# Regrouping of the sequences for the routed-expert sort in the attention plus mixture-of-experts kernel

A Trainium2 kernel in raw Bass, reviewed for correctness before it was run.

## The reference

~~~python
import numpy as np
import jax
import jax.numpy as jnp
def _softmax(x, axis=-1):
    return jax.nn.softmax(x, axis=axis)
def _gelu(x):
    return jax.nn.gelu(x, approximate=True)
def _silu(x):
    return jax.nn.silu(x)
def _sigmoid(x):
    return jax.nn.sigmoid(x)
def _layernorm(x, axis=-1, eps=1e-05):
    m = jnp.mean(x, axis=axis, keepdims=True)
    v = jnp.var(x, axis=axis, keepdims=True)
    return (x - m) / jnp.sqrt(v + eps)
def _scatter_add(tgt, idx, src, axis=0):
    return tgt.at[idx].add(src)
def _segment_sum(src, seg, n):
    return jax.ops.segment_sum(src, seg, n)
kernel_name = 'mk_seq_postln_d1_jaxref_r8_7b682f'
def setup_inputs(seed: int=0):
    np.random.seed(seed)
    _w = jnp.asarray
    def _L0_attn_setup():
        import jax, jax.numpy as jnp
        import numpy as np
        D_MODEL = 128
        NUM_HEADS = 16
        D_K = D_MODEL // NUM_HEADS
        ROPE_THETA = 10000.0
        def _apply_rope(t):
            S, dk = (t.shape[-2], t.shape[-1])
            inv_freq = 1.0 / ROPE_THETA ** (jnp.arange(0, dk, 2) / dk)
            angles = jnp.outer(jnp.arange(S), inv_freq)
            cos = jnp.repeat(jnp.cos(angles), 2, axis=-1).astype(t.dtype)
            sin = jnp.repeat(jnp.sin(angles), 2, axis=-1).astype(t.dtype)
            t_even = t[..., 0::2]
            t_odd = t[..., 1::2]
            t_rot = jnp.stack([-t_odd, t_even], axis=-1).reshape(t.shape)
            return t * cos + t_rot * sin
        key = jax.random.key(seed)
        kx, kq, kk, kv, ko = jax.random.split(key, 5)
        B, S = (4, 256)
        std = (2.0 / (D_MODEL + D_MODEL)) ** 0.5
        def w(k):
            return jax.random.truncated_normal(k, -3.0, 3.0, (D_MODEL, D_MODEL), jnp.float32) * std
        return {'x': jax.random.normal(kx, (B, S, D_MODEL), jnp.float32), 'Wq': w(kq), 'Wk': w(kk), 'Wv': w(kv), 'Wo': w(ko)}
    _L0_attn_in = _L0_attn_setup()
    def _L0_ffn_setup():
        import jax, jax.numpy as jnp
        import numpy as np
        D, H, E, K, S = (128, 256, 8, 2, 1)
        B, L = (4, 256)
        key = jax.random.key(seed)
        ks = jax.random.split(key, 9)
        std = 0.02
        return {'x': jax.random.normal(ks[0], (B, L, D), dtype=jnp.float32), 'router_w': jax.random.normal(ks[1], (E, D), dtype=jnp.float32) * std, 'experts_bias': jnp.zeros((E,), dtype=jnp.float32), 'w1': jax.random.normal(ks[2], (E, D, H), dtype=jnp.float32) * std, 'w3': jax.random.normal(ks[3], (E, D, H), dtype=jnp.float32) * std, 'w2': jax.random.normal(ks[4], (E, H, D), dtype=jnp.float32) * std, 'sw1': jax.random.normal(ks[5], (S, D, H), dtype=jnp.float32) * std, 'sw3': jax.random.normal(ks[6], (S, D, H), dtype=jnp.float32) * std, 'sw2': jax.random.normal(ks[7], (S, H, D), dtype=jnp.float32) * std}
    _L0_ffn_in = _L0_ffn_setup()
    _d = {'L0_attn_x': _L0_attn_in['x'], 'L0_attn_Wq': _L0_attn_in['Wq'], 'L0_attn_Wk': _L0_attn_in['Wk'], 'L0_attn_Wv': _L0_attn_in['Wv'], 'L0_attn_Wo': _L0_attn_in['Wo'], 'L0_ffn_router_w': _L0_ffn_in['router_w'], 'L0_ffn_experts_bias': _L0_ffn_in['experts_bias'], 'L0_ffn_w1': _L0_ffn_in['w1'], 'L0_ffn_w3': _L0_ffn_in['w3'], 'L0_ffn_w2': _L0_ffn_in['w2'], 'L0_ffn_sw1': _L0_ffn_in['sw1'], 'L0_ffn_sw3': _L0_ffn_in['sw3'], 'L0_ffn_sw2': _L0_ffn_in['sw2']}
    _x0 = _d['L0_attn_x']
    _d['L0_attn_x'] = jax.random.normal(jax.random.fold_in(jax.random.key(seed), 1), (8, 512, 128), dtype=_x0.dtype)
    del _x0
    return _d
def reference(L0_attn_x, L0_attn_Wq, L0_attn_Wk, L0_attn_Wv, L0_attn_Wo, L0_ffn_router_w, L0_ffn_experts_bias, L0_ffn_w1, L0_ffn_w3, L0_ffn_w2, L0_ffn_sw1, L0_ffn_sw3, L0_ffn_sw2):
    def _L0_attn_ref(x, Wq, Wk, Wv, Wo):
        import jax, jax.numpy as jnp
        import numpy as np
        D_MODEL = 128
        NUM_HEADS = 16
        D_K = D_MODEL // NUM_HEADS
        ROPE_THETA = 10000.0
        def _apply_rope(t):
            S, dk = (t.shape[-2], t.shape[-1])
            inv_freq = 1.0 / ROPE_THETA ** (jnp.arange(0, dk, 2) / dk)
            angles = jnp.outer(jnp.arange(S), inv_freq)
            cos = jnp.repeat(jnp.cos(angles), 2, axis=-1).astype(t.dtype)
            sin = jnp.repeat(jnp.sin(angles), 2, axis=-1).astype(t.dtype)
            t_even = t[..., 0::2]
            t_odd = t[..., 1::2]
            t_rot = jnp.stack([-t_odd, t_even], axis=-1).reshape(t.shape)
            return t * cos + t_rot * sin
        B, S, D = x.shape
        H, dk = (NUM_HEADS, D_K)
        q = jnp.einsum('bsi,io->bso', x, Wq).reshape(B, S, H, dk).swapaxes(1, 2)
        k = jnp.einsum('bsi,io->bso', x, Wk).reshape(B, S, H, dk).swapaxes(1, 2)
        v = jnp.einsum('bsi,io->bso', x, Wv).reshape(B, S, H, dk).swapaxes(1, 2)
        q = _apply_rope(q)
        k = _apply_rope(k)
        scores = jnp.einsum('bhqd,bhkd->bhqk', q, k) / dk ** 0.5
        causal = jnp.tril(jnp.ones((S, S), dtype=bool))
        scores = jnp.where(causal, scores, -jnp.inf)
        attn = jax.nn.softmax(scores, axis=-1)
        out = jnp.einsum('bhqk,bhkd->bhqd', attn, v)
        out = out.swapaxes(1, 2).reshape(B, S, D)
        return jnp.einsum('bsi,io->bso', out, Wo)
    def _L0_ffn_ref(x, router_w, experts_bias, w1, w3, w2, sw1, sw3, sw2):
        import jax, jax.numpy as jnp
        import numpy as np
        D, H, E, K, S = (128, 256, 8, 2, 1)
        B, L = (4, 256)
        b, l, d = x.shape
        xf = x.reshape(-1, d)
        sg = jnp.einsum('td,sdh->tsh', xf, sw1)
        su = jnp.einsum('td,sdh->tsh', xf, sw3)
        shared_out = jnp.einsum('tsh,shd->td', jax.nn.silu(sg) * su, sw2)
        logits = xf @ router_w.T + experts_bias
        rw, sel = jax.lax.top_k(logits, K)
        rw = jax.nn.softmax(rw.astype(jnp.float32), axis=-1).astype(x.dtype)
        cw = (jax.nn.one_hot(sel, E, dtype=x.dtype) * rw[..., None]).sum(axis=1)
        g = jnp.einsum('td,edh->teh', xf, w1)
        u = jnp.einsum('td,edh->teh', xf, w3)
        eo = jax.nn.silu(g) * u
        moe_out = jnp.einsum('te,teh,ehd->td', cw, eo, w2)
        return (moe_out + shared_out).reshape(b, l, d)
    x = L0_attn_x
    x = _layernorm(x + _L0_attn_ref(x, L0_attn_Wq, L0_attn_Wk, L0_attn_Wv, L0_attn_Wo), axis=-1)
    x = _layernorm(x + _L0_ffn_ref(x, L0_ffn_router_w, L0_ffn_experts_bias, L0_ffn_w1, L0_ffn_w3, L0_ffn_w2, L0_ffn_sw1, L0_ffn_sw3, L0_ffn_sw2), axis=-1)
    return x
_drawn_inputs = setup_inputs
def setup_inputs(seed=0):
    import zlib
    import numpy as np
    out = dict(_drawn_inputs(seed))
    spreads = {'L0_ffn_experts_bias': (0.0, 0.8)}
    factors = {'L0_ffn_router_w': 8.0,
     'L0_ffn_w1': 8.0,
     'L0_ffn_w3': 8.0,
     'L0_ffn_w2': 8.0,
     'L0_ffn_sw1': 6.965,
     'L0_ffn_sw3': 6.879,
     'L0_ffn_sw2': 6.885}
    for name, (base, spread) in spreads.items():
        noise = np.random.default_rng([zlib.crc32(name.encode()), seed]).standard_normal(out[name].shape)
        drawn = base * np.exp(spread * noise) if base else spread * noise
        out[name] = jnp.asarray(drawn.astype(out[name].dtype))
    for name, factor in factors.items():
        out[name] = (out[name] * factor).astype(out[name].dtype)
    return out
~~~

## The kernel before

This version passed the check below.

Parts that the change does not touch are left out, as marked.

~~~python
from contextlib import ExitStack
import numpy as np
import concourse.bass as bass
from concourse import mybir
ALU = mybir.AluOpType
ACT = mybir.ActivationFunctionType
F32 = mybir.dt.float32
BF16 = mybir.dt.bfloat16
I32 = mybir.dt.int32
U32 = mybir.dt.uint32
AX_X = mybir.AxisListType.X
P = 128
NEG = -3.0e38
EPS = 1e-5
TWO_ONES = float(np.array([0x3F803F80], np.uint32).view(np.float32)[0])
SLOTS = [(0, 0), (0, 1), (1, 0), (1, 1), (0, 2), (2, 0)]
SORTED = [[0, 1], [2, 3], [4, 5], [6], [7]]
VALUES_AT, V_AT = 2.51, 3.53
PREVIOUS = [(3.03, "heads_T", 0), (4.64, "norm", 0), (5.05, "heads_T", 1), (5.57, "norm", 1), (7.66, "out_T", 0),
            (8.42, "out", 0), (8.0, "ln1_stats", 0), (8.57, "ln1", 0), (9.32, "x1_T", 0),
            (11.45, "router", 0), (12.18, "weights", 0)]
NEXT = [(5.04, "x_T", 0), (6.01, "project", 0), (6.95, "project", 1), (8.45, "rope", 0), (10.6, "rest", 0),
        (11.92, "low", 0)]
MAX_AT = [(24.28, 36.36, 37.18), (7.0, 16.32, 16.98)]
COUNT_AT, RANK_AT, SCATTER_AT, SCATTER_STEP = 12.6, 13.0, 13.6, 0.7
SHARED_AT, SHARED_STEP = 12.0, 2.4
ROUTED_AT, ROUTED_MARGIN = 28.0, 1.0
STEP_APART = 0.9
T_BEFORE, TANH_AFTER, GLU_AFTER, DOWN_AFTER, STORE_AFTER = 1.4, 0.4, 0.8, 1.5, 2.0
GATHER_AFTER, GATHER_STEP, COMBINE_AFTER = 4.0, 0.5, 2.0
def build_block(nc, x, wq, wk, wv, wo, cos, sin, ident, mask, router, bias, experts, consts, out):
    B, S, D = x.shape
    NE = experts.shape[0]
    E = NE - 1
    W = experts.shape[2]
    H = 16
    DK = D // H
    T = S // P
    SCALE = float(DK) ** -0.5
    KS = DK * len(SLOTS)
    KZ = 96
    KM = KZ + 3
    PER_PV = 4
    HH = H // 2
    MAX_UNITS = []
    for half in range(2):
        for i in range(T):
            stride = {0: 128, 1: 256, 2: 512, 3: 512}[i]
            n = S // stride
            MAX_UNITS += [(i, half * HH + h, n, stride) for h in range(0, HH, n)]
    NA = len(MAX_UNITS)
    NAH = NA // 2
    PAIR_UNITS = [[(0, 1, 0), (0, 3, 3 * P)], [(0, 0, 0)], [(1, 1, 0), (1, 3, 3 * P)], [(1, 0, 0)],
                  [(0, 2, 0), (1, 2, 2 * P)]]
    NU = len(PAIR_UNITS)
    NB = NU * (H // 2)
    GROUPS = H // PER_PV
    UPG = NB // GROUPS
    PRING = 2 * UPG
    group_of = {s: g for g, members in enumerate(SORTED) for s in members}
    TILES = [2 * len(members) * S // P + E - 1 for members in SORTED]
    NT = max(TILES)
    MOST = max(len(members) for members in SORTED) * T
    XQ = 4
    XRING, WRING, YRING, HRING, TRING = 3, 4, 4, 3, 3
    X1RING, ACCRING = 4, 5
    events = []
    def add(at, kind, *key):
        events.append((at, len(events), kind, key))
    def period(s):
        return NB * s
    for s in range(B):
        now = period(s)
        for v in range(NB):
            add(now + v, "scores", s, v)
        for g in range(GROUPS):
            add(now + VALUES_AT + UPG * (g + 1), "values", s, g)
        for at, kind, n in PREVIOUS:
            add(now + NB + at, kind, s, n)
        add(now + V_AT, "v", s, 0)
        for at, kind, n in NEXT:
            add(now - NB + at, kind, s, n)
        for half, (begin, end, rows) in enumerate(MAX_AT):
            start = now - NB if half == 0 else now
            for k in range(NAH):
                add(start + begin + (end - begin) * k / (NAH - 1), "max", s, NAH * half + k)
            add(start + rows, "max_rows", s, half)
        add(now - NB + 1.0, "load_x", s)
        add(now + NB + 0.5, "load_residual", s)
        add(now - NB + 12.5, "store_parts", s)
        add(now - NB + 20.5, "stack", s, 0)
        add(now - NB + 37.4, "maxima", s, 0)
        add(now + 0.7 if s > 0 else now - 19.0, "stack", s, 1)
        add(now + 17.2, "maxima", s, 1)
        for t in range(T):
            add(now + NB + SHARED_AT + SHARED_STEP * t, "step", "shared", s, t)
    begins = [period(members[-1] + 1) + ROUTED_AT for members in SORTED]
    begins.append(begins[-1] + TILES[-1])
    gathered_from = []
    for g, members in enumerate(SORTED):
        over = period(members[-1] + 1)
        add(over + COUNT_AT, "count", g)
        add(over + RANK_AT, "rank", g)
        n = 0
        for s in members:
            for t in range(T):
                for r in range(2):
                    add(over + SCATTER_AT + SCATTER_STEP * n, "scatter", g, s, t, r)
                    n += 1
        for q in range((TILES[g] + XQ - 1) // XQ):
            step = (begins[g + 1] - begins[g] - ROUTED_MARGIN) / TILES[g]
            at = begins[g] + step * XQ * (q - 2) if q > 2 else begins[g] - T_BEFORE - 1.0 + 0.01 * q
            add(at + 0.2, "load_rows", g, q)
        for k in range(TILES[g]):
            step = (begins[g + 1] - begins[g] - ROUTED_MARGIN) / TILES[g]
            at = begins[g] + step * k
            add(at, "step", "routed", g, k)
            add(max(at - step * (WRING - 1) + 0.3, over + RANK_AT + 0.5 + 0.01 * k), "weight", g, k)
            last_at = at
        n = 0
        for s in members:
            begin = last_at + GATHER_AFTER + GATHER_STEP * n
            for t in range(T):
                for r in range(2):
                    add(last_at + GATHER_AFTER + GATHER_STEP * n, "gather", g, s, t, r)
                    n += 1
            end = last_at + GATHER_AFTER + GATHER_STEP * n
            add(end + COMBINE_AFTER, "combine", s)
            add(end + COMBINE_AFTER + 1.0, "ln2_stats", s)
            add(end + COMBINE_AFTER + 2.0, "ln2", s)
            add(end + COMBINE_AFTER + 3.0, "out_rows", s)
    steps, last_at = [], None
    for at, _, kind, key in sorted(events):
        if kind == "step":
            last_at = at if last_at is None else max(at, last_at + STEP_APART)
            steps.append((last_at, key))
    for i, (at, key) in enumerate(steps):
        if key[0] == "routed":
            add(at - T_BEFORE, "T", *key[1:])
        add(at, "gate", i)
        add(at + TANH_AFTER, "tanh", i)
        add(at + GLU_AFTER, "glu", i)
        add(at + DOWN_AFTER, "down", i)
        add(at + STORE_AFTER, "shared_rows" if key[0] == "shared" else "store_rows", i)
    STEP = [key for _, key in steps]
    step_of = {key: i for i, key in enumerate(STEP)}
    order = [(kind, key) for _, _, kind, key in sorted(events) if kind != "step"]
    pv_use, m_use, xy_use, weight_use, rows_use, routed_use, shared_use = {}, {}, {}, {}, {}, {}, {}
    for kind, key in order:
        if kind in ("x_T", "v", "values", "max_rows", "out_T", "out", "x1_T"):
            pv_use[(kind, *key)] = len(pv_use)
        if kind == "project":
            for n in range(2):
                m_use[(kind, *key, n)] = len(m_use)
        if kind == "max":
            m_use[(kind, *key)] = len(m_use)
        if kind == "heads_T":
            for n in range(2):
                m_use[(kind, *key, n)] = len(m_use)
        if kind in ("router", "count", "rank", "T", "down"):
            xy_use[(kind, *key)] = len(xy_use)
        if kind == "weight":
            weight_use[key] = len(weight_use)
        if kind == "load_rows":
            rows_use[key] = len(rows_use)
        if kind == "T":
            routed_use[key] = len(routed_use)
    for i, key in enumerate(STEP):
        if key[0] == "shared":
            shared_use[i] = len(shared_use)
    weight_step = [step_of[("routed", *key)] for key in weight_use]
    rows_key = list(rows_use)
    routed_key = list(routed_use)
    with ExitStack() as ctx:
        def sb(name, shape, dt=F32):
            return ctx.enter_context(nc.sbuf_tensor(name, shape, dt))
        def sem(name):
            return ctx.enter_context(nc.semaphore(name))
        wq_sb = sb("wq_sb", [P, D]); wk_sb = sb("wk_sb", [P, D]); wv_sb = sb("wv_sb", [P, D])
        wo_sb = sb("wo_sb", [P, D])
        wqr_sb = sb("wqr_sb", [P, D]); wkr_sb = sb("wkr_sb", [P, D])
        cos_sb = sb("cos_sb", [P, S]); sin_sb = sb("sin_sb", [P, S])
        ident_sb = sb("ident_sb", [P, P]); mask_f = sb("mask_f", [P, P])
        ident_bf = sb("ident_bf", [P, P], BF16); mask_bf = sb("mask_bf", [P, P], BF16)
        bias_sb = sb("bias_sb", [P, E]); router_sb = sb("router_sb", [P, E])
        consts_sb = sb("consts_sb", [P, consts.shape[1]])
        minus_half = sb("minus_half", [P, T]); zeros = sb("zeros", [P, D])
        x_t = sb("x_t", [P, T, D]); x_r = sb("x_r", [P, T, D]); xT = sb("xT", [P, S])
        qk = sb("qk", [P, 2, S]); rest = sb("rest", [P, 2, S])
        parts = sb("parts", [P, 3, 2, S], BF16)
        stack = sb("stack", [KM, 2, H, S], BF16)
        va = sb("va", [P, T, H, 32])
        negmax = sb("negmax", [P, H, T]); mrest = sb("mrest", [HH * T, P])
        mparts = sb("mparts", [HH * T, 3, P], BF16)
        probs = sb("probs", [P, PRING, S])
        ot = sb("ot", [P, GROUPS, S]); rden = sb("rden", [P, T, H]); on = sb("on", [P, T, D])
        onT = sb("onT", [P, S])
        r1 = sb("r1", [P, T, D]); stats = sb("stats", [P, T, 6]); mv = sb("mv", [P, T, 2])
        veps = sb("veps", [P, T]); rstd = sb("rstd", [P, T])
        x1 = sb("x1", [P, X1RING, T, D]); x1T = sb("x1T", [P, 2, S])
        logits = sb("logits", [P, T, E]); top = sb("top", [P, T, 8]); topi = sb("topi", [P, T, 8], U32)
        topf = sb("topf", [P, T, 2]); gap = sb("gap", [P, T]); egap = sb("egap", [P, T])
        den2 = sb("den2", [P, T]); rw = sb("rw", [P, B, T, 2])
        hot = sb("hot", [P, 2, B, T, E]); both = sb("both", [P, B, T, E])
        above = sb("above", [E, MOST]); tiles_of = sb("tiles_of", [E, 1]); padded = sb("padded", [E, P])
        place = sb("place", [P, 2, MOST, E]); slot_f = sb("slot_f", [P, 2, MOST]); slot = sb("slot", [P, 2, B, T], U32)
        reached = sb("reached", [1, NT, E]); expert_f = sb("expert_f", [1, NT]); expert = sb("expert", [1, 2, NT], I32)
        w_shared = sb("w_shared", [P, W]); w_tile = sb("w_tile", [P, WRING, W])
        xg = sb("xg", [P, XRING, XQ, D]); xgT = sb("xgT", [P, TRING, P])
        th = sb("th", [P, 2, 2 * P]); gate = sb("gate", [P, 2, 2 * P]); hid = sb("hid", [P, HRING, 2 * P])
        y_routed = sb("y_routed", [P, YRING, D]); y_shared = sb("y_shared", [P, 2, D])
        yg = sb("yg", [P, 2, T, 2, D])
        acc = sb("acc", [P, ACCRING, T, D])
        stats2 = sb("stats2", [P, T, 6]); mv2 = sb("mv2", [P, T, 2])
        veps2 = sb("veps2", [P, T]); rstd2 = sb("rstd2", [P, T])
        y_sb = sb("y_sb", [P, T, D])
        scratch = nc.dram_tensor("parts_scratch", [3, 2, P, S], BF16).ap()
        rows_in = [nc.dram_tensor(f"rows_in{n}", [NT * P, D], F32).ap() for n in range(2)]
        rows_out = [nc.dram_tensor(f"rows_out{n}", [NT * P, D], F32).ap() for n in range(2)]
        ps = ctx.enter_context(nc.psum_tensor("ps", [P, 8, S], F32))
        SC, M, PV, GU, XY = 0, 2, 4, 5, 7
# ... lines 222 to 250 left out
        STACK = 16 * 2 * len(SLOTS)
        FIRST_LOADS = 6
        def scatters_before(g):
            return sum(2 * T * len(SORTED[n]) for n in range(g % 2, g + 1, 2))
        def stores_of(n, g):
            return sum(1 for i, key in enumerate(routed_key) if i % YRING == n and key[0] <= g)
        @block.sync
        def _(sp):
# ... lines 259 to 309 left out
            def store_rows(i):
# ... lines 311 to 313 left out
                if k == 0 and g >= 2:
                    for s in SORTED[g - 2]:
                        sp.wait_ge(gathered[s % 2], 16 * 2 * T * (s // 2 + 1))
                sp.dma_start(rows_out[g % 2][k * P:(k + 1) * P, :], y_routed[:, use % YRING, :])\
# ... lines 318 to 359 left out
        def _(pool):
# ... lines 361 to 392 left out
            def scatter(g, s, t, r):
                if s == SORTED[g][0] and t == 0 and r == 0:
                    pool.wait_ge(slot_done, g + 1)
                    if g < 2:
# ... lines 397 to 404 left out
            def gather(g, s, t, r):
                if s == SORTED[g][0] and t == 0 and r == 0:
                    for n in range(YRING):
                        pool.wait_ge(rows_stored[n], 16 * stores_of(n, g))
# ... lines 409 to 535 left out
        def _(pe):
# ... lines 537 to 645 left out
            def count_experts(g):
                members = SORTED[g]
                pe.wait_ge(hot_done, members[-1] + 1)
                xy_bank_free(("count", g))
# ... lines 650 to 654 left out
            def rank(g):
                members = SORTED[g]
                n = len(members) * T
                s0 = members[0]
# ... lines 659 to 750 left out
        def _(dve):
# ... lines 752 to 816 left out
            ROUTE = 6
# ... lines 818 to 847 left out
            def pad_counts(g):
                n = len(SORTED[g]) * T
                use = xy_use[("count", g)]
                dve.wait_ge(xy_full, use + 1)
# ... lines 852 to 856 left out
            def place_rows(g):
                members = SORTED[g]
                n = len(members) * T
                s0, s1 = members[0], members[-1] + 1
# ... lines 861 to 946 left out
_INS = ["x", "wq", "wk", "wv", "wo", "cos", "sin", "ident", "mask", "router", "bias", "experts", "consts"]
def kernel(L0_attn_x, L0_attn_Wq, L0_attn_Wk, L0_attn_Wv, L0_attn_Wo, L0_ffn_router_w, L0_ffn_experts_bias,
# ... lines 949 to 952 left out
    B, S, D = L0_attn_x.shape
    H, E = 16, L0_ffn_w1.shape[0]
# ... lines 955 to 960 left out
    experts = np.concatenate([one(np.asarray(L0_ffn_w1), np.asarray(L0_ffn_w3), np.asarray(L0_ffn_w2)),
                              one(np.asarray(L0_ffn_sw1), np.asarray(L0_ffn_sw3), np.asarray(L0_ffn_sw2))], axis=0)
    most = max(len(members) for members in SORTED) * S // P
    tiles = max(2 * len(members) * S // P + E - 1 for members in SORTED)
    wide = lambda row: np.tile(np.asarray(row, np.float32), (P, 1))
    square = lambda f: np.pad(f(np.ones((E, E), np.float32)), ((0, P - E), (0, 0)))
# ... lines 967 to 979 left out
    args = [nc.dram_tensor(f"in_{k}", arrays[f"in_{k}"].shape, mybir.dt.from_np(arrays[f"in_{k}"].dtype),
                           kind="ExternalInput").ap() for k in _INS]
    out = nc.dram_tensor("out", (B, S, D), F32, kind="ExternalOutput").ap()
# ... lines 983 to 986 left out
~~~

## The change

The routed experts run over groups of sequences whose tokens are sorted by expert into 128-row tiles. The version merges the last two single-sequence groups into one pair, so that all four groups have the same shape. That brings the routed tiles from 99 down to 92, because one set of seven padding tiles disappears, and it gives group 2 a full two-sequence window for its steps. The schedule, ring uses and semaphore targets are all derived from `SORTED`.

~~~diff
--- before.py
+++ after.py
@@ -13,9 +13,9 @@
 NEG = -3.0e38
 EPS = 1e-5
 TWO_ONES = float(np.array([0x3F803F80], np.uint32).view(np.float32)[0])
 SLOTS = [(0, 0), (0, 1), (1, 0), (1, 1), (0, 2), (2, 0)]
-SORTED = [[0, 1], [2, 3], [4, 5], [6], [7]]
+SORTED = [[0, 1], [2, 3], [4, 5], [6, 7]]
 VALUES_AT, V_AT = 2.51, 3.53
 PREVIOUS = [(3.03, "heads_T", 0), (4.64, "norm", 0), (5.05, "heads_T", 1), (5.57, "norm", 1), (7.66, "out_T", 0),
             (8.42, "out", 0), (8.0, "ln1_stats", 0), (8.57, "ln1", 0), (9.32, "x1_T", 0),
             (11.45, "router", 0), (12.18, "weights", 0)]
~~~

## The check

The check is the build for the chip, then a run in the instruction-level simulator with its race detector on. The run must end, and the outputs must be finite and agree with the reference within bounds. The ways it can end:

A. it passes
B. a data race: two accesses to the same memory (SBUF, PSUM or DRAM) that nothing orders, a PSUM bank conflict among them
C. a semaphore race: a wait that different increments can meet, or an increment or clear that is not ordered with a wait and can change what the wait sees
D. deadlock or hang: instructions wait on each other for ever, whether the build finds the cycle, the simulator stops, or the run times out
E. NaN or inf turns up in an output or on the way
F. wrong values: finite, but they differ from the reference by more than the check allows
G. a read of memory that was never written or still holds another tile's data, or an access out of bounds
H. the build refuses the kernel: no space, an operand or instruction that the hardware rules do not allow, or a check of the builder such as low-precision accumulation
I. the chip stops the program with an error

## The review, before the run

**Sizes.** T is 4 and E is 8. `TILES` becomes [23, 23, 23, 23], where it was [23, 23, 23, 15, 15]. `NT` = 23 and `MOST` = 8 are unchanged, so no SBUF tile, DRAM buffer or host constant changes shape. A pair has 2048 routed rows. Rounding eight experts up to tiles needs at most 16 + 7 = 23 tiles, so no slot exceeds `NT * P`.

**Schedule.** NB is 40. `begins` becomes 108, 188, 268, 348, with 371 as the end.
- Group 2 has step 79/23 = 3.43, like groups 0 and 1. Shared steps of sequences 6 and 7 fall at the same offsets as those of 2 and 3 in group 0.
- Group 3's count, rank and scatter sit at 332.6, 333.0 and 333.6 to 344.1. Sequence 7's router and weights are at 331.45 and 332.18, the offset every pair has.
- The first row load is at 345.8, after the last scatter.

**Fast tail, the place deserving least trust.** The step is 22/23 = 0.957, where it was 14/15 = 0.933. Both exceed `STEP_APART`. The steady order is the same: gate(k+1) 0.957, T(k+3) 1.47, down(k) 1.5, glu(k+1) 1.76, gate(k+2) 1.91, store 2.0. T(k+3) still precedes down(k), by only 0.03, and T(k+3) reuses an `xgT` slot that gate(k) has already read.

Sixteen gathers for sequences 4 and 5 now fall inside this tail, at 347.6 to 355.1.
- Suppose the weight loads share Pool's queue. Up to the eighth gather (351.07), weights reach k = 5, which needs down(1) and glu(1) at 349.8. The combine that waits on the gathers is at 353.6 on DVE, behind that glu.
- For sequence 5, weights reach k = 10, which needs down(6) and glu at 354.5. The combine is at 357.6.
- No engine therefore waits on work queued behind its own wait.
- The rows gathered belong to group 2, whose stores are queued by 345.6.

**rows_out.** Group 3 writes `rows_out[1]`, last read by the gathers of [2, 3]. `sp.wait_ge(gathered[s % 2], 16 * 2 * T * (s // 2 + 1))` asks for 256 on each semaphore, exactly two sequences of eight gathers. Sequence 4's gathers share `gathered[0]` and may start first. They reuse the `yg` half that sequence 2's combine reads, so with that reuse guarded, 256 is reached before their increments. This addresses the hazard of two DMAs in flight on one semaphore, described in the Trainium skill's "DMA: Bandwidth & Descriptors".

**Stores against gathers.** `stores_of(n, g)` counts from `routed_key`, so its targets follow the new 92 uses. A group 3 store on ring n must reuse `y_routed` slot n. If that reuse waits for the previous store, as in every earlier group, it cannot stand in for a missing group 2 increment.

**rows_in.** `scatters_before(3)` is 16 + 16 = 32, the right total for parity 1. Group 3 follows group 1, which has the same 23 tiles. Rows that group 3 does not scatter hold finite data from the first fill or from group 1, as for group 2 before the change.

**Other rings.**
- `x1[s % 4]`: a writer at s = 4 to 7 replaces sequences 0 to 3, whose groups are unchanged.
- `acc` with five slots: sequences 6 and 7 reuse the slots of 1 and 2, finished near 201 and 277.
- `yg`: the pair 6, 7 follows 4, 5, whose combines are at 353.6 and 357.6. The new gathers start at 373.
- `w_tile`: group 2's last weight is at 333.6 and group 3's first at 345.4, so use order follows step order.
- `xg`: six loads per group. Group 3 starts at use 18, after group 2's last T at 342.2.
- `slot`, `rw` and `hot` are indexed by sequence. `expert` has two halves, and group 3 reuses group 1's.

**Hardcoded group counts.** Visible users such as `count_experts`, `rank`, `pad_counts`, `place_rows` and `group_of` all take `SORTED[g]` or its length. A literal five in an omitted part is the remaining risk.

**Numerics.** Each token meets the same experts and weights. Only its row position moves.

Chances: A 91%, B 2%, C 1%, D 3%, E 0.5%, F 1%, G 1%, H 0.3%, I 0.2%.

Forecast: A

## The result

The version passed the check. It also gave the right result on a Trainium2 chip.

## An earlier try

An earlier version of this change deadlocked:

~~~text
DeadlockException: Deadlock detected!
simulate(): machine quiescent with 11 timeline(s) still parked — deadlock:
  core 0 I-10876: parked on SemWait { wait: SyncWait { sync_type: semaphore, id: 114, ant_name: Some("m_full"), wait_mode: sem_ge_imm, wait_value: Some(214), wait_reg: None }, receive_overhead_ns: 7 }
  core 0 I-10878: parked on DeviceAcquire { device: Engine { engine: DVE, component: WAIT_STAGE }, role: OTHER, parts: DeviceParts { mask: 65535, mode: 0 } }
  core 0 I-10880: parked on DeviceAcquire { device: Engine { engine: DVE, component: WAIT_STAGE }, role: OTHER, parts: DeviceParts { mask: 65535, mode: 0 } }
  core 0 I-10882: parked on DeviceAcquire { device: Engine { engine: DVE, component: WAIT_STAGE }, role: OTHER, parts: DeviceParts { mask: 65535, mode: 0 } }
  core 0 I-10884: parked on DeviceAcquire { device: Engine { engine: DVE, component: WAIT_STAGE }, role: OTHER, parts: DeviceParts { mask: 65535, mode: 0 } }
  core 0 I-2361: parked on SemWait { wait: SyncWait { sync_type: semaphore, id: 129, ant_name: Some("exp_done"), wait_mode: sem_ge_imm, wait_value: Some(148), wait_reg: None }, receive_overhead_ns: 35 }
[cut]
~~~

From that version to this one:

~~~diff
--- before.py
+++ after.py
@@ -8,19 +8,19 @@
 BF16 = mybir.dt.bfloat16
 I32 = mybir.dt.int32
 U32 = mybir.dt.uint32
 AX_X = mybir.AxisListType.X
 P = 128
 NEG = -3.0e38
 EPS = 1e-5
 TWO_ONES = float(np.array([0x3F803F80], np.uint32).view(np.float32)[0])
 SLOTS = [(0, 0), (0, 1), (1, 0), (1, 1), (0, 2), (2, 0)]
-SORTED = [[0, 1, 2], [3, 4, 5], [6, 7]]
+SORTED = [[0, 1], [2, 3], [4, 5], [6, 7]]
 VALUES_AT, V_AT = 2.51, 3.53
 PREVIOUS = [(3.03, "heads_T", 0), (4.64, "norm", 0), (5.05, "heads_T", 1), (5.57, "norm", 1), (7.66, "out_T", 0),
             (8.42, "out", 0), (8.0, "ln1_stats", 0), (8.57, "ln1", 0), (9.32, "x1_T", 0),
             (11.45, "router", 0), (12.18, "weights", 0)]
 NEXT = [(5.04, "x_T", 0), (6.01, "project", 0), (6.95, "project", 1), (8.45, "rope", 0), (10.6, "rest", 0),
         (11.92, "low", 0)]
 MAX_AT = [(24.28, 36.36, 37.18), (7.0, 16.32, 16.98)]
 COUNT_AT, RANK_AT, SCATTER_AT, SCATTER_STEP = 12.6, 13.0, 13.6, 0.7
 SHARED_AT, SHARED_STEP = 12.0, 2.4
@@ -57,19 +57,19 @@
     GROUPS = H // PER_PV
     UPG = NB // GROUPS
     PRING = 2 * UPG
     group_of = {s: g for g, members in enumerate(SORTED) for s in members}
     TILES = [2 * len(members) * S // P + E - 1 for members in SORTED]
     NT = max(TILES)
     MOST = max(len(members) for members in SORTED) * T
     XQ = 4
     XRING, WRING, YRING, HRING, TRING = 3, 4, 4, 3, 3
-    X1RING, ACCRING = 4, 6
+    X1RING, ACCRING = 4, 5
     events = []
     def add(at, kind, *key):
         events.append((at, len(events), kind, key))
     def period(s):
         return NB * s
     for s in range(B):
         now = period(s)
         for v in range(NB):
             add(now + v, "scores", s, v)
~~~

## Why

**The group size decides whether every scatter is queued before the first row load.** A group scatters 8 times per sequence, from `COUNT_AT, RANK_AT, SCATTER_AT, SCATTER_STEP = 12.6, 13.0, 13.6, 0.7`. With two members, the last of 16 scatters is at offset 13.6 + 15 × 0.7 = 24.1. The first `load_rows` is at 28.0 − 1.4 − 1.0 + 0.2 = 25.8, and the first `T` at 26.6. All four groups are now pairs, so each has this margin of 1.7. For group 3 the two events are at 344.1 and 345.8.

**The earlier try fits a break of exactly this order.** Its first group was `[0, 1, 2]`, with 24 scatters at 133.6 to 149.7 and `begins[0]` = 148. The schedule around the stop, in order, was:

- first `load_rows` at 145.8;
- `max` use 212 at 146.58;
- `T` of group 0's first tile at 146.6;
- `scores` unit 147 (sequence 3, v = 27) at 147.0;
- `max` use 213 at 147.16;
- the last four scatters at 147.6 to 149.7.

The use numbers come from 26 M uses before period 0, 48 in period 0, then 52 per period. Before the `max` units of sequence 4, period 3 adds 4 for `heads_T`, 4 for `project` and 22 for `max`. Those units therefore start at use 208.

DVE was parked on `m_full` ≥ 214. If that wait is use + 1, as in `dve.wait_ge(xy_full, use + 1)`, it needs use 213. Another instruction was parked on `exp_done` ≥ 148, which is unit 147 if the semaphore counts units. Both uses lie just after the first `T`, and use 212 lies just before it. This points to PE stopped at that `T`, or at `scores` unit 147 right behind it; PE's own wait is not in the lines shown.

The likely cycle has three links:

- `T` waits for the rows, and their load waits for all of the group's scatters.
- The last scatters stand behind a wait in Pool's queue.
- That wait needs a result of PE work placed after `T`.

The `exp_done` waiter could be that Pool instruction, but its engine is not printed. The load standing in Pool's own queue would close a cycle as well. The trace does not choose between them. The retry also changed `ACCRING` from 6 to 5, and no run separates the two edits.

**`rows_out` reuse.** Group 3 writes `rows_out[1]`, last gathered for sequences 2 and 3. `sp.wait_ge(gathered[s % 2], 16 * 2 * T * (s // 2 + 1))` asks for 256 on each semaphore, the full total of two sequences of eight gathers. Sequence 4's gathers also count on `gathered[0]` and are scheduled from 347.6, before group 3's first store at 350.0. The total therefore covers sequence 2's gathers if the `yg` reuse, whose wait is left out, holds sequence 4's gathers behind sequence 2's combine. A target short of the full total could let a store overwrite rows still being gathered (not run).

**`rows_in` reuse.** `scatters_before(3)` gives 16 + 16 = 32. It sums over `len(SORTED[n])`, so the merge updates it. Tile totals also follow `SORTED`, and `NT` and `MOST` keep their sizes of 23 and 8.

**The fast tail.** Group 3 steps every 22/23 = 0.957, above `STEP_APART`. `T(k+3)` falls at 1.47 and `down(k)` at 1.5, so their order is kept by 0.03. The pass shows that this order works. Groups 0 to 2, with step 79/23, already run `T(k+3)` after `down(k)`; no run shows that order at the fast step.

The bodies of `load_rows`, `T` and `weight` are left out, so their waits are inferred.

## On a chip

This version also gave the right result on a Trainium2 chip, so one open point is whether other timings could expose an order that one run did not meet. The Trainium skill's "DMA: Bandwidth & Descriptors" says DMAs in flight on one semaphore can fill each other's counts early; the visible `gathered` wait asks for the full total of the gathers it guards, but later gathers count on the same semaphore, so it also rests on the `yg` reuse wait. That wait and the other omitted ones cannot be judged from the code shown.

## The review in hindsight

The forecast was right. The deciding line was "The first row load is at 345.8, after the last scatter", together with `TILES` becoming [23, 23, 23, 23]. The counts for `rows_out` (256) and `rows_in` (32) addressed two reuse hazards that the merge touches, the first on the stated condition that the `yg` reuse is guarded.

One weakness is real. The scatter-to-load order got a single sentence, without the margin of 1.7 or its dependence on group size, and the fast tail was named as the place deserving least trust. The earlier try fits a break of the scatter order instead. `SCATTER_AT + SCATTER_STEP * n` grows by 5.6 per member, while `ROUTED_AT` is a constant 28.0. Working that out for three members would have put the last scatter at 29.7, after the first load at 25.8, and shown one order that limits `SORTED`.

## What to carry to other kernels

When a change resizes groups in a static schedule, recompute every event whose time grows with the group against every event at a fixed offset, and check that producers still come first in code order. Counts derived from the group list can all be right while the order is wrong. In a deadlock report, turn each parked semaphore value into a use number and a schedule time: waits whose missing producers all fall just after one event can point at the engine that stopped there.
